# A change to a kernel

A Trainium2 kernel in raw Bass. Each change is traced through the code before it is run; then its result is given, and at the end why.

## The kernel

This version passes the check below. Parts that the changes do not touch are left out, as marked.

~~~python
from contextlib import ExitStack
import numpy as np
import concourse.bass as bass
from concourse import mybir
F32 = mybir.dt.float32
BF16 = mybir.dt.bfloat16
I32 = mybir.dt.int32
ALU = mybir.AluOpType
ACT = mybir.ActivationFunctionType
AX_X = mybir.AxisListType.X
RMAX = bass.bass_isa.ReduceOp.max
RADD = bass.bass_isa.ReduceOp.add
P = 128
# ... lines 14 to 25 left out
GI = 4
TI = TG * GI
GE = TG * P
IE = TI * P
# ... lines 30 to 34 left out
LAG_MERGE, LAG_SUM, LAG_FF1, LAG_FF2 = 6, 7, 8, 9
def sweep(eng, lo, hi, peel, rest, body, n=2):
# ... lines 37 to 53 left out
def gps_layer(nc, x, src, dst, W, att_src, att_dst, gnn_bias, Wqkv, Wproj, bproj, ln_g, ln_b, Wg1, bg1, Wg2, bg2,
              wr, br, w1, b1, w2, b2, out, n_nodes):
    NT = x.shape[0] // P
    NI = src.shape[0] // IE
    NG = NI * GI
    KEEP = n_nodes // 2 - 1
    ROWS = NT * P + P
    XC = NT // 7
    with ExitStack() as ctx:
# ... lines 63 to 65 left out
        def S(name):
            if name not in named:
                named[name] = ctx.enter_context(nc.semaphore(name))
            return named[name]
        bank = [ctx.enter_context(nc.psum_tensor(f"bank{n}", [P, 512], F32)) for n in range(8)]
# ... lines 71 to 84 left out
        hotT = sb("hotT", [P, IE], BF16)
        ident = sb("ident", [P, P])
        ones = sb("ones", [P, P])
        iota_row = sb("iota_row", [P, P])
        iota_col = sb("iota_col", [P, 1])
# ... lines 90 to 124 left out
        wts = sb("wts", [P, NT])
# ... lines 126 to 150 left out
        flat_ring = ring[:, :, :].rearrange("p a b -> p (a b)")
# ... lines 152 to 161 left out
        V = nc.vector
        A = nc.scalar
        T = nc.tensor
        def chain(eng, name):
            count = [0]
            def then(ins):
                count[0] += 1
                ins.then_inc(S(name), 1)
            def settle():
                eng.wait_ge(S(name), count[0])
            return then, settle
        with nc.Block() as block:
# ... lines 174 to 200 left out
            def _(sp):
                sp.dma_start(ed_i[:, 0:IE], src.rearrange("(k e) -> k e", e=IE)).then_inc(S("edges_in"), 16)
                sp.dma_start(ed_i[:, IE:2 * IE], dst.rearrange("(k e) -> k e", e=IE)).then_inc(S("edges_in"), 16)
                for o, i in wide:
                    sp.dma_start(o, i).then_inc(S("weights_in"), 16)
                with nc.allow_non_contiguous_dma(reason="small columns"):
                    for o, i in columns:
                        sp.dma_start(o, i).then_inc(S("weights_in"), 16)
                for n in range(7):
                    sp.dma_start(big[:, n * XC:(n + 1) * XC, :],
                                 x.rearrange("(t p) c -> p t c", p=P)[:, n * XC:(n + 1) * XC, :]).then_inc(S(f"x{n}_in"), 16)
                sp.wait_ge(S("breaks_made"), 1)
                for h in range(HEADS):
                    sp.dma_start(brk_d[:, :, h, :], br_f.rearrange("k (g e) -> k g e", g=GI)).then_inc(S("lists_out"), 16)
                sp.wait_ge(S("dloc_made"), 1)
                sp.dma_start(dloc_d, dl_b).then_inc(S("lists_out"), 16)
                sp.wait_ge(S("zeroed"), 1)
                sp.dma_start(adst_d[NT * P:ROWS, :], zero[:, 0:SPLIT // 2].bitcast(BF16)).then_inc(S("zeros_out"), 16)
                sp.wait_ge(S("weights_in"), n_weights)
            @block.gpsimd
            def _(pool):
                pool.iota(iota_i[:, :], pattern=[[1, P]], base=0, channel_multiplier=0).then_inc(S("pool_made"), 1)
                pool.iota(iota_ci[:, :], pattern=[[0, 1]], base=0, channel_multiplier=1).then_inc(S("pool_made"), 1)
# ... lines 224 to 262 left out
            def _(dve):
# ... lines 264 to 271 left out
                V.tensor_scalar(ident[:, :], iota_row[:, :], iota_col[:, 0:1], None, ALU.is_equal).then_inc(S("ident_made"), 1)
# ... lines 273 to 283 left out
                V.tensor_copy(dl_b.rearrange("k (g j p) -> k g j p", g=GI, j=TG), dl_f.rearrange("k (g p j) -> k g j p", g=GI, j=TG)).then_inc(S("dloc_made"), 1)
# ... lines 285 to 354 left out
            def _(act):
                for n in range(2):
                    act.wait_ge(S("root_asked"), n + 1)
                    e = xs[:, 0, 192:192 + NT]
                    A.activation(e, e, ACT.Sqrt).then_inc(S("root_made"), 1)
            @block.tensor
            def _(pe):
                pe.wait_ge(S("ident_made"), 1)
                pe.wait_ge(S("lists_made"), 1)
                for n, lists in enumerate((ed_f[:, 0:IE], dl_f, br_f)):
                    for half in range(2):
                        if n:
                            pe.wait_ge(S("lists_copied"), 2 * n - 1 + half)
                        for q in range(8 * half, 8 * half + 8):
                            at = lists.rearrange("k (g p j) -> k g p j", g=GI, j=TG)[:, q // TG, :, q % TG]
                            mm = T.transpose(bank[2 + half][:, (q % 8) * NI:(q % 8 + 1) * NI], at, ident[0:NI, 0:NI])
                        mm.then_inc(S("lists_turned"), 1)
                pe.wait_ge(S("lnb_spread"), CT)
                for t in range(CT):
                    mm = T.matmul(bank[0][:, 0:GH], sc[:, 0, t * P:(t + 1) * P], wa_s[:, t, C + 2 * HEADS:WA],
                                  start=(t == 0), stop=(t == CT - 1))
                mm.then_inc(S("lnb_used"), 1)
        gate_cols = slice(C + 2 * HEADS, WA)
        feat = parts[:, :, :, :].rearrange("p u a b -> p u (a b)")
        with nc.Block() as block:
            @block.sync
            def _(sp):
                def clear(t):
                    sp.dma_start(parts_d[:, bass.ds(t * P, P), :].rearrange("n p c -> p n c"),
                                 zero[:, 0:SW].unsqueeze(1).to_broadcast([P, 2, SW])).then_inc(S("zeros_out"), 16)
# ... lines 385 to 401 left out
            @block.vector
            def _(dve):
                def first(i, u):
                    if not known_below(i, 2):
                        dve.wait_ge(S("turned"), i - 1)
                    V.tensor_scalar(xs[:, u, :], big[:, bass.ds(i, 1), :].rearrange("p a c -> p (a c)"),
                                    mean[:, bass.ds(i, 1)], rstd[:, bass.ds(i, 1)], ALU.subtract,
# ... lines 409 to 436 left out
                def body(i, u):
                    if not isinstance(i, int) or i + 1 < NT:
                        second(i + 1, 1 - u)
                    if not isinstance(i, int) or i + 2 < NT:
# ... lines 441 to 449 left out
            @block.scalar
            def _(act):
                def keep_turned(i, u):
                    act.wait_ge(S("turn_copied"), i + 1)
                    A.activation(xnT[:, bass.ds(i, 1), :].rearrange("p a c -> p (a c)"), sa[:, u, :],
                                 ACT.Copy).then_inc(S("xnT_kept"), 1)
                def body(i, u):
                    if not isinstance(i, int) or i + 1 < NT:
                        keep_turned(i + 1, 1 - u)
                    act.wait_ge(S("keys_done"), i + 1)
                    A.activation(big[:, bass.ds(i, 1), :].rearrange("p a c -> p (a c)"), bank[4 + u][:, 0:C],
                                 ACT.Identity, bias=padneg[:, bass.ds(i, 1)]).then_inc(S("keys_kept"), 1)
                    act.wait_ge(S("hid_asked"), i + 1)
                    if not known_below(i, 2):
                        act.wait_ge(S("hid_turned"), i - 1)
                    A.activation(sd[:, u, 0:GH], sc[:, u, 0:GH], ACT.Gelu).then_inc(S("hid_made"), 1)
                keep_turned(0, 0)
                sweep(act, 0, NT, 4, 3, body)
            @block.tensor
            def _(pe):
                def turn(i, u):
# ... lines 471 to 473 left out
                    for t in range(CT):
                        mm = T.transpose(bank[u][:, t * P:(t + 1) * P], xs[:, u, t * P:(t + 1) * P], ident[:, :])
                    mm.then_inc(S("turned"), 1)
                def products(i, u):
# ... lines 478 to 480 left out
                    for t in range(CT):
                        mm = T.matmul(bank[2 + u][:, 0:WA], sa[:, u, t * P:(t + 1) * P], wa_s[:, t, :],
# ... lines 483 to 486 left out
                    for t in range(CT):
                        mm = T.matmul(bank[4 + u][:, 0:C], sa[:, u, t * P:(t + 1) * P], wk_s[:, t, :],
                                      start=(t == 0), stop=(t == CT - 1))
                    mm.then_inc(S("keys_done"), 1)
                def hidden(i, u):
# ... lines 492 to 494 left out
                    T.matmul(bank[6 + u][0:GH, 0:P], sd[:, u, 0:GH], ident[:, :], start=True, stop=True).then_inc(S("hid_turned"), 1)
                def body(i, u):
                    if not isinstance(i, int) or i + 1 < NT:
# ... lines 498 to 514 left out
        with nc.Block() as block:
            @block.gpsimd
            def _(pool):
                pool.partition_all_reduce(cmax, rmax, P, RMAX).then_inc(S("cmax_made"), 1)
                pool.wait_ge(S("order_checked"), 1)
                then, settle = chain(pool, "pool3")
                then(pool.partition_all_reduce(bad[:, 3:4], bad[:, 2:3], P, RADD))
                settle()
                then(pool.tensor_scalar(bad[0:1, 0:1], bad[0:1, 3:4], 1.0, None, ALU.min))
                settle()
                then(pool.tensor_copy(bad_i[:, :], bad[0:1, 0:1]))
                then(pool.tensor_scalar(g_tmp, g_first, -1.0, float(NT * P), ALU.mult, ALU.add))
                settle()
                then(pool.tensor_scalar(g_tmp, g_tmp, bad[0:1, 0:1], None, ALU.mult))
                settle()
                then(pool.tensor_tensor(g_tmp, g_tmp, g_first, ALU.add))
                settle()
                then(pool.tensor_copy(write_i[:, :], g_tmp))
                settle()
            @block.sync
            def _(sp):
                sp.wait_ge(S("adst_split"), 3)
                with nc.allow_non_contiguous_dma(reason="small rows"):
                    sp.dma_start(adst_d[0:NT * P, :].rearrange("(t p) c -> p t c", p=P), adst_p[:, :, :]
                                 ).then_inc(S("adst_out"), 16)
                sp.wait_ge(S("adst_out"), 16)
                sp.wait_ge(S("zeros_out"), 16 * (NT + 2))
            @block.vector
            def _(dve):
                then, settle = chain(dve, "dve3")
                for u in range(2):
                    V.tensor_copy(idx[:, u, :], srcT[:, u, :]).then_inc(S("idx_made"), 1)
                then(V.tensor_reduce(bad[0:NI, 0:1], rises, AX_X, ALU.add))
                then(V.tensor_reduce(bad[0:1, 1:2], g_viol, AX_X, ALU.add))
                settle()
                V.tensor_tensor(bad[:, 2:3], bad[:, 0:1], bad[:, 1:2], ALU.add).then_inc(S("order_checked"), 1)
                then(V.scalar_tensor_tensor(less_mean[:, :], mean[:, :], -1.0, rstd[:, :], ALU.mult, ALU.mult))
                for n in range(3):
                    part = adst_p[:, :, n * HEADS:(n + 1) * HEADS]
                    V.tensor_copy(part, adst_s[:, :, :]).then_inc(S("adst_split"), 1)
                    if n < 2:
                        dve.wait_ge(S("adst_split"), n + 1)
                        then(V.tensor_tensor(adst_s[:, :, :], adst_s[:, :, :], part, ALU.subtract))
                        settle()
# ... lines 559 to 562 left out
        def every_tile(eng, body):
            with eng.If(eng.value_load(bad_i[0:1, 0:1], min_val=0, max_val=1) > 0):
                body(0)
                with eng.Fori(1, NI * TI) as i:
                    body(i)
        with nc.Block() as block:
            @block.sync
            def _(sp):
                def body(i):
                    if not known_below(i, 1):
                        sp.wait_ge(S("gen_put"), 16 * i)
                    with nc.allow_non_contiguous_dma(reason="a column of indices"):
                        for n, a in enumerate((src, dst)):
                            sp.dma_start(gen_i[:, n:n + 1], a.rearrange("(t p) -> t p", p=P)[bass.ds(i, 1), :]
                                         .rearrange("a p -> p a")).then_inc(S("gen_in"), 16)
                every_tile(sp, body)
            @block.gpsimd
            def _(pool):
                def body(i):
                    made, put, new = number(pool, i + 1), number(pool, 16 * i), number(pool, i + 1)
                    pool.wait_ge(S("idx_made"), 2)
                    pool.wait_ge(S("gen_clamped"), made)
                    if not known_below(i, 1):
                        pool.wait_ge(S("gen_put"), put)
                    for to, table, n in ((g_rows[:, 0:AW], feat_d, 0), (g_dst, adst_d, 2), (g_held, part_d[0], 2)):
                        pool.indirect_dma_start(out=to, out_offset=None, in_=table,
                                                in_offset=bass.IndirectOffsetOnAxis(ap=gen_i[:, n:n + 1], axis=0)
                                                ).then_inc(S("gen_rows"), 16)
                    pool.wait_ge(S("idx_made"), 2)
                    pool.wait_ge(S("gen_new"), new)
                    pool.indirect_dma_start(out=part_d[0], out_offset=bass.IndirectOffsetOnAxis(ap=gen_i[:, 2:3], axis=0),
                                            in_=g_new, in_offset=None).then_inc(S("gen_put"), 16)
                every_tile(pool, body)
            @block.tensor
            def _(pe):
                def body(i):
                    pe.wait_ge(S("gen_spread"), 5 * i + 1)
                    T.matmul(bank[0][:, 0:P], g_spread[:, 0, :], ident[:, :], start=True, stop=True
                             ).then_inc(S("gen_turned"), 1)
                    pe.wait_ge(S("gen_spread"), 5 * i + 5)
                    for h in range(HEADS):
                        mm = T.matmul(bank[1][:, h * P:(h + 1) * P], g_spread[:, h, :], ident[:, :], start=True, stop=True)
                    mm.then_inc(S("gen_turned"), 1)
                    pe.wait_ge(S("gen_scaled"), 2 * i + 2)
                    T.matmul(bank[2][:, 0:AW], g_same, g_rows[:, 0:AW], start=True, stop=True).then_inc(S("gen_summed"), 1)
                every_tile(pe, body)
            @block.scalar
            def _(act):
                def body(i):
                    act.wait_ge(S("gen_asked"), 2 * i + 2)
                    A.activation(m[:, 32:40], m[:, 24:32], ACT.Exp).then_inc(S("gen_exp"), 1)
                every_tile(act, body)
            @block.vector
            def _(dve):
                steps_of_tile = [0]
                def body(i):
                    count = [0]
                    def then(ins):
                        count[0] += 1
                        ins.then_inc(S("gen_dve"), 1)
                    def settle():
                        dve.wait_ge(S("gen_dve"), steps_of_tile[0] * i + count[0])
# ... lines 625 to 627 left out
                    then(V.tensor_scalar(m[:, 0:1], m[:, 0:1], float(ROWS - 1), None, ALU.min))
                    settle()
                    V.tensor_copy(gen_i[:, 2:3], m[:, 0:1]).then_inc(S("gen_clamped"), 1)
                    V.tensor_scalar(g_spread[:, 0, :], ones[:, :], m[:, 0:1], None, ALU.mult).then_inc(S("gen_spread"), 1)
                    dve.wait_ge(S("gen_turned"), 2 * i + 1)
                    then(V.tensor_scalar(g_same, bank[0][:, 0:P], m[:, 0:1], None, ALU.is_equal))
                    settle()
                    then(V.tensor_scalar(g_pen, g_same, 1.0, BIG, ALU.subtract, ALU.mult))
                    dve.wait_ge(S("gen_rows"), 48 * i + 48)
                    then(V.tensor_reduce(m[:, 4:8], g_dst.rearrange("p (n h) -> p h n", n=3), AX_X, ALU.add))
# ... lines 638 to 642 left out
                    for h in range(HEADS):
                        V.tensor_scalar(g_spread[:, h, :], ones[:, :], m[:, 4 + h:5 + h], None, ALU.mult
                                        ).then_inc(S("gen_spread"), 1)
                    dve.wait_ge(S("gen_turned"), 2 * i + 2)
                    then(V.tensor_tensor(g_max, bank[1][:, :].rearrange("p (h n) -> p h n", h=HEADS),
                                         g_pen.unsqueeze(1).to_broadcast([P, HEADS, P]), ALU.add))
                    then(V.tensor_scalar(m[:, 12:13], g_held[:, SW - 1:SW], 1.0, BIG, ALU.subtract, ALU.mult))
                    settle()
                    then(V.tensor_reduce(m[:, 8:12], g_max, AX_X, ALU.max))
# ... lines 652 to 655 left out
                    V.tensor_tensor(m[:, 24:28], m[:, 16:20], m[:, 20:24], ALU.subtract).then_inc(S("gen_asked"), 1)
                    V.tensor_tensor(m[:, 28:32], m[:, 4:8], m[:, 20:24], ALU.subtract).then_inc(S("gen_asked"), 1)
# ... lines 658 to 660 left out
                    V.tensor_tensor(feats, feats, m[:, 36:40].unsqueeze(2).to_broadcast([P, HEADS, HD]), ALU.mult
                                    ).then_inc(S("gen_scaled"), 1)
                    then(V.tensor_tensor(g_new[:, 0:C].rearrange("p (h d) -> p h d", h=HEADS),
                                         g_held[:, 0:C].rearrange("p (h d) -> p h d", h=HEADS),
                                         m[:, 32:36].unsqueeze(2).to_broadcast([P, HEADS, HD]), ALU.mult))
# ... lines 666 to 673 left out
        bk_e, bk_t, bk_m, bk_o = bank[0], bank[1], bank[4], bank[5]
        MCOL = TI * SPLIT
        slot = [slice(u * TI, (u + 1) * TI) for u in range(2)]
        def tile(a, i):
            return a[:, bass.ds(i, 1), :].rearrange("p a c -> p (a c)")
        def by_head(a):
            return a.rearrange("p (h d) -> p h d", h=HEADS)
        def steps(eng, parts_of_body):
            loop_from = LAG_FF2 + 2 + (LAG_FF2 % 2)
            def body(k, u):
                for lo, hi, f in parts_of_body:
                    if (lo <= k < hi) if isinstance(k, int) else hi > loop_from:
                        f(k - lo, (u - lo) % 2)
            for k in range(loop_from):
                body(k, k % 2)
            loop_to = NI - 2 - NI % 2
            with eng.Fori(loop_from // 2, loop_to // 2) as half:
                for u in range(2):
                    body(half * 2 + u, u)
            for k in range(loop_to, NT + LAG_FF2):
                body(k, k % 2)
        CHUNKS = [(0, 12)] + [(n, n + 4) for n in range(12, 44, 4)] + [(44, NT)]
# ... lines 696 to 707 stand in the diff
                def fill(k, u):
                    for g in range(GI):
                        made, used = number(pool, k + 1), None
                        if not known_below(k, 2):
                            used = number(pool, GI * (k - 2) + g + 1)
                        pool.wait_ge(S("idx_made"), 2)
                        if g == 0:
                            pool.wait_ge(S("idx_made"), made)
                        if used is not None:
# ... lines 717 to 722 stand in the diff
                    return sp.value_load(base_i[0:1, bass.ds(k * GI + g, 1)], min_val=0, max_val=n_nodes - 1)
                def prefetch(k, u):
                    if not known_below(k, 1):
                        sp.wait_ge(S("hotT_made"), k)
                    sp.dma_start(dlb[:, :], dloc_d[bass.ds(k, 1), :].to_broadcast([P, IE])).then_inc(S("dlb_in"), 16)
                    first = [base(k, g) for g in range(GI)]
                    if not known_below(k, 2):
                        sp.wait_ge(S("scores_done"), k - 1)
                    for g in range(GI):
# ... lines 732 to 742 left out
                def windows(k, u):
                    for g in range(GI):
                        first = sp.value_load(write_i[0:1, bass.ds(k * GI + g, 1)], min_val=0, max_val=NT * P)
                        sp.wait_ge(S("sums_kept"), GI * k + g + 1)
# ... lines 747 to 750 left out
                def load_node(i, u):
                    upto = i + LAG_MERGE - 1
                    upto = number(sp, 32 * (min(upto, NI) if isinstance(i, int) else upto))
# ... lines 754 to 773 left out
                def context(k, u):
                    lo, hi = CHUNKS[k]
                    sweep(sp, lo + 4 if lo else 0, min(hi + 4, NT), 0 if lo else 4, 0, load_again, n=4)
# ... lines 777 to 784 left out
                steps(sp, [CONTEXT_A(context), MERGE(load_node), (0, NI - 1, ahead), WINDOWS(windows), CONTEXT_B(context),
                           (0, NI - 1, breaks_ahead)])
            @block.vector
            def _(dve):
                keys = lambda i: big[:, bass.ds(i, 1), :].rearrange("p a c -> p (a c)")
                def less(i):
                    V.tensor_tensor(keys(i), keys(i), cmax, ALU.subtract).then_inc(S("keys_less"), 1)
                def context_tile(i, u):
                    if not isinstance(i, int) or i + 2 < NT:
# ... lines 794 to 798 left out
                def context(k, u):
                    lo, hi = CHUNKS[k]
                    sweep(dve, lo, hi, 2 if lo == 0 else 0, 3 if hi == NT else 0, context_tile)
                def fold(k, u):
                    then, settle = chain(dve, "dve_fold")
# ... lines 804 to 831 left out
                def one_hots(k, u):
                    dve.wait_ge(S("dlb_in"), 16 * k + 16)
                    if not known_below(k, 1):
                        dve.wait_ge(S("scores_done"), k)
                    V.tensor_scalar(hotT[:, :], dlb[:, :], iota_col[:, 0:1], None, ALU.is_equal
                                    ).then_inc(S("hotT_made"), 1)
                def hots_ahead(k, u):
                    one_hots(k + 1, 1 - u)
                def edge_hot(k, g):
                    if not known_below(k, 1):
                        dve.wait_ge(S("sums_done"), GI * (k - 1) + g + 1)
                    tiles = slice(g * TG, (g + 1) * TG)
                    V.tensor_tensor(hot[:, tiles, :], iota_row[:, :].unsqueeze(1).to_broadcast([P, TG, P]),
                                    dlocT[:, bass.ds(k, 1), tiles].rearrange("p a q -> p (a q)").unsqueeze(2)
                                    .to_broadcast([P, TG, P]), ALU.is_equal).then_inc(S("hot_made"), 1)
                def edge_hots(k, u):
                    for g in range(GI):
                        edge_hot(k, g)
                def merge_weights(i, u):
                    m = mg[:, u, :]
                    dve.wait_ge(S(f"node_in{u}"), 24 * (i - u) + 48)
                    V.tensor_scalar(m[:, 0:2], parts[:, u, :, SW - 1], 1.0, BIG, ALU.subtract, ALU.mult
                                    ).then_inc(S("merge_steps"), 1)
                    dve.wait_ge(S("merge_steps"), 8 * i + 1)
                    V.tensor_tensor(m[:, 2:10].rearrange("p (n h) -> p n h", n=2), parts[:, u, :, C + HEADS:C + 2 * HEADS],
                                    m[:, 0:2].unsqueeze(2).to_broadcast([P, 2, HEADS]), ALU.add).then_inc(S("merge_steps"), 1)
# ... lines 858 to 860 left out
                    V.tensor_tensor(m[:, 14:22].rearrange("p (n h) -> p n h", n=2),
                                    m[:, 2:10].rearrange("p (n h) -> p n h", n=2),
                                    m[:, 10:14].unsqueeze(1).to_broadcast([P, 2, HEADS]), ALU.subtract
                                    ).then_inc(S("merge_asked"), 1)
                def scores(k, u):
                    to = lk[:, u, :, :].rearrange("p j x -> p (j x)")
                    dve.wait_ge(S("scores_done"), k + 1)
                    V.tensor_reduce(to.rearrange("p (q h) -> p q h", h=HEADS),
                                    bk_e[:, 0:MCOL].rearrange("p (q n h) -> p q h n", n=3, h=HEADS), AX_X, ALU.add
                                    ).then_inc(S("dst_summed"), 1)
                    for g in range(GI):
                        dve.wait_ge(S(f"rows_in{u}{g}"), 32 * (k - u) + 64)
                    if not (isinstance(k, int) and k + 2 >= NI):
# ... lines 874 to 878 left out
                    four = lk[:, u, :, :].rearrange("p j (g h) -> p j g h", g=GI)
                    V.tensor_tensor(four, four, ring[:, slot[u], C:C + HEADS].rearrange("p (g j) h -> p j g h", g=GI),
# ... lines 881 to 893 left out
                def differences(k, u):
# ... lines 895 to 897 left out
                    V.tensor_tensor(diff[:, :, :].rearrange("p j x -> p (j x)"),
                                    lk[:, u, :, :].rearrange("p j x -> p (j x)"), bk_e[:, MCOL:MCOL + TG * TI],
                                    ALU.subtract).then_inc(S("diff_made"), 1)
                    last = lastT[:, bass.ds(k, 1), :].rearrange("p a q -> p (a q)")
                    V.tensor_tensor(ring[:, slot[u], C + HEADS:C + 2 * HEADS].rearrange("p (g j) h -> p j g h", g=GI),
                                    bk_e[:, MCOL:MCOL + TG * TI].rearrange("p (j g h) -> p j g h", j=TG, g=GI),
                                    last.rearrange("p (g j) -> p j g", g=GI).unsqueeze(3)
                                    .to_broadcast([P, TG, GI, HEADS]), ALU.mult).then_inc(S("maxcol_made"), 1)
# ... lines 906 to 908 left out
                def messages(k, u):
                    dve.wait_ge(S("ex_made"), k + 1)
                    for g in range(GI):
                        rows = ring[:, u * TI + g * TG:u * TI + (g + 1) * TG, :]
                        feats = rows[:, :, 0:C].rearrange("p q (h d) -> p q h d", h=HEADS)
                        V.tensor_tensor(feats, feats, rows[:, :, C:C + HEADS].unsqueeze(3)
                                        .to_broadcast([P, TG, HEADS, HD]), ALU.mult).then_inc(S("scaled"), 1)
                def merge(i, u):
# ... lines 917 to 924 left out
                    V.scalar_tensor_tensor(m[:, 42:46], m[:, 38:42], 0.0, m[:, 38:42], ALU.is_equal, ALU.add
# ... lines 926 to 929 left out
                    V.tensor_tensor(two(m[:, 50:58]), two(m[:, 22:30]), m[:, 46:50].unsqueeze(1)
                                    .to_broadcast([P, 2, HEADS]), ALU.mult).then_inc(S("merge_steps"), 1)
                    dve.wait_ge(S("merge_steps"), 8 * i + 8)
                    for n, to in enumerate((sa[:, u, :], parts[:, u, 1, 0:C])):
                        V.tensor_tensor(by_head(to), by_head(parts[:, u, n, 0:C]),
                                        m[:, 50 + 4 * n:54 + 4 * n].unsqueeze(2).to_broadcast([P, HEADS, HD]), ALU.mult
# ... lines 936 to 940 left out
                def normed(i, u):
# ... lines 942 to 944 left out
                    V.tensor_scalar(xn2, sd[:, u, :], bn[:, u, 6:7], bn[:, u, 9:10], ALU.subtract, ALU.mult
                                    ).then_inc(S("xn2_made"), 1)
                    dve.wait_ge(S("xn2_made"), i + 1)
                    if not known_below(i, 1):
                        dve.wait_ge(S("routed"), i)
# ... lines 950 to 953 left out
                    V.tensor_tensor(wts[:, bass.ds(i, 1)], mg[:, u, 60:61], padneg[:, bass.ds(i, 1)], ALU.add
                                    ).then_inc(S("routed"), 1)
                def sums(i, u):
# ... lines 957 to 962 left out
                    dve.wait_ge(S("gnn_added"), i + 1)
                    V.tensor_tensor(sd[:, u, :], sd[:, u, :], xs[:, u, :], ALU.add).then_inc(S("x1_made"), 1)
                    dve.wait_ge(S("x1_made"), i + 1)
                    V.bn_stats(bn[:, u, 0:6], sd[:, u, :]).then_inc(S("bn_made"), 1)
                    dve.wait_ge(S("idx_made"), 2)
                    dve.wait_ge(S("bn_made"), i + 1)
                    V.bn_aggr(bn[:, u, 6:8], bn[:, u, 0:6]).then_inc(S("var_made"), 1)
                V.memset(exp_sum, 0.0).then_inc(S("exp_zeroed"), 1)
# ... lines 971 to 981 stand in the diff
                    act.wait_ge(S("keys_less"), i + 1)
                    keys = big[:, bass.ds(i, 1), :].rearrange("p a c -> p (a c)")
                    A.activation(keys, keys, ACT.Exp).then_inc(S("keys_exp"), 1)
                    if not isinstance(i, int) or i + 1 < NT:
                        renorm(i + 1, (u + 1) % 4)
                def renorm(i, u):
                    if not known_below(i, 2):
# ... lines 989 to 992 left out
                def context(k, u):
                    lo, hi = CHUNKS[k]
                    sweep(act, lo, hi, 4 if lo == 0 else 0, 1 if hi == NT else 0, context_tile, n=4)
                def exps(k, u):
                    act.wait_ge(S("diff_made"), k + 1)
                    A.activation(ring[:, slot[u], C:C + HEADS].rearrange("p (g j) h -> p j g h", g=GI),
                                 diff[:, :, :].rearrange("p j (g h) -> p j g h", g=GI), ACT.Exp).then_inc(S("ex_made"), 1)
# ... lines 1000 to 1007 left out
                def keep_one(k, g):
                    act.wait_ge(S("sums_done"), GI * k + g + 1)
                    if not (known_below(k, 1) and g < 2):
                        act.wait_ge(S(f"window_out{g % 2}"), 16 * (2 * k + g // 2))
                    A.activation(wout[:, g % 2, :], bank[2 + g % 2][:, 0:SW], ACT.Copy).then_inc(S("sums_kept"), 1)
                def keep_first(k, u):
                    keep_one(k, 0)
                def keep_others(k, u):
                    for g in range(1, GI):
# ... lines 1017 to 1040 left out
                context(0, 0)
                steps(act, [CONTEXT_A(context), FF1(inverse_root), WINDOWS(keep_first), MERGE(merge_exp), WINDOWS(keep_others),
                            MERGE(gates), FF1(keep_turned), CONTEXT_B(context), EDGES(exps), FF1(hidden)])
            @block.tensor
            def _(pe):
                def context_tile(i, u):
                    pe.wait_ge(S("keys_exp"), i + 1)
                    pe.wait_ge(S("renormed"), i + 1)
                    s, e = known_below(i, 1), isinstance(i, int) and i == NT - 1
                    for t in range(CT):
                        mm = T.matmul(bank[4 + t][:, 0:C], sc[:, u, t * P:(t + 1) * P],
                                      big[:, bass.ds(i, 1), :].rearrange("p a c -> p (a c)"), start=s, stop=e)
                    mm.then_inc(S("context_added"), 1)
                def context(k, u):
                    lo, hi = CHUNKS[k]
                    sweep(pe, lo, hi, 2 if lo == 0 else 0, 2 if hi == NT else 0, context_tile)
                def fold(k, u):
                    pe.wait_ge(S("exp_added"), NT)
                    T.matmul(bank[6][0:1, 0:C], ones[:, 0:1], exp_sum, start=True, stop=True).then_inc(S("exp_summed"), 1)
                    pe.wait_ge(S("totals_kept"), 1 + CT)
                    for t in range(CT):
                        mm = T.matmul(bank[7][:, t:t + 1], totals[:, t * P:(t + 1) * P], ones[0:1, 0:1], start=True, stop=True)
                    mm.then_inc(S("sums_turned"), 1)
                    pe.wait_ge(S("wqv_in"), 32)
                    for t in range(CT):
                        for c in range(CT):
                            mm = T.matmul(bank[6][:, t * P:(t + 1) * P], sc[:, c, t * P:(t + 1) * P],
                                          feat[:, c, t * P:(t + 1) * P], start=(c == 0), stop=(c == CT - 1))
                        mm.then_inc(S("context_made"), 1)
                    for t in range(CT):
                        for c in range(CT):
                            mm = T.transpose(bank[4 + t][:, c * P:(c + 1) * P], wq_s[:, c, t * P:(t + 1) * P], ident[:, :])
# ... lines 1073 to 1075 left out
                    for c in range(CT):
                        for t in range(CT):
                            mm = T.matmul(bank[7][:, c * C + t * P:c * C + (t + 1) * P], sa[:, t, c * P:(c + 1) * P],
                                          xs[:, 0, t * P:(t + 1) * P], start=True, stop=True)
                    mm.then_inc(S("folded"), 1)
                def mixer(i, u):
# ... lines 1082 to 1085 left out
                    for t in range(CT):
                        for c in range(CT):
                            mm = T.matmul(bk_m[:, t * P:(t + 1) * P], wqc_s[:, c, t * P:(t + 1) * P],
# ... lines 1089 to 1094 left out
                    for t in range(CT):
                        mm = T.matmul(bk_m[:, C + t * P:C + (t + 1) * P], wg2_s[:, t * P:(t + 1) * P], hidT[:, u, :],
                                      start=True, stop=True)
                    mm.then_inc(S("gate_done"), 1)
                def scores(k, u):
# ... lines 1100 to 1103 left out
                    for g in range(GI):
                        for j in range(TG):
                            q = j * GI + g
                            mm = T.matmul(bk_e[:, q * SPLIT:(q + 1) * SPLIT], hotT[:, (g * TG + j) * P:(g * TG + j + 1) * P],
                                          stat[:, u, g, :], start=True, stop=True)
                    mm.then_inc(S("scores_done"), 1)
                def turn_scores(k, u):
                    pe.wait_ge(S("leaky_made"), k + 1)
                    if isinstance(k, int) and k <= LAG_SUM:
# ... lines 1113 to 1116 left out
                    for j in range(TG):
                        mm = T.transpose(bk_t[0:TI, :].rearrange("r (e j) -> r j e", j=TG)[:, j, :], lk[:, u, j, :],
                                         ident[:, :])
                    mm.then_inc(S("scores_turned"), 1)
                def turn_maxima(k, u):
                    pe.wait_ge(S("max_made"), k + 1)
                    for j in range(TG):
                        mm = T.matmul(bk_e[:, MCOL + j * TI:MCOL + (j + 1) * TI],
# ... lines 1125 to 1127 left out
                def ff2(i, u):
# ... lines 1129 to 1131 left out
                    for m in range(FT):
                        mm = T.matmul(bk_o[:, 0:C], hT[:, m, :], w2_s[:, m, :], start=(m == 0), stop=(m == FT - 1))
# ... lines 1134 to 1140 left out
                def window_sums(k, u, groups):
                    for g in groups:
                        pe.wait_ge(S("hot_made"), GI * k + g + 1)
                        pe.wait_ge(S("scaled"), GI * k + g + 1)
                        if not (known_below(k, 1) and g < 2):
                            pe.wait_ge(S("sums_kept"), GI * k + g - 1)
                        for j in range(TG):
                            q = u * TI + g * TG + j
                            mm = T.matmul(bank[2 + g % 2][:, 0:SW], hot[:, g * TG + j, :], ring[:, q, 0:SW],
                                          start=(j == 0), stop=(j == TG - 1))
                        mm.then_inc(S("sums_done"), 1)
                def project(i, u):
# ... lines 1153 to 1155 left out
                    if not (isinstance(i, int) and i + LAG_SUM >= NI):
                        pe.wait_ge(S("forth_made"), i + LAG_SUM + 1)
                    for t in range(CT):
                        mm = T.matmul(bk_t[:, 0:C], sc[:, u, t * P:(t + 1) * P], wproj_s[:, t, :],
                                      start=(t == 0), stop=(t == CT - 1))
                    mm.then_inc(S("proj_done"), 1)
                def turn_normed(i, u):
# ... lines 1163 to 1165 left out
                    for t in range(CT):
                        mm = T.transpose(bank[7][:, t * P:(t + 1) * P], xn2[:, t * P:(t + 1) * P], ident[:, :])
                    mm.then_inc(S("xn2_turned"), 1)
                def ff1(i, u):
                    pe.wait_ge(S("xn2T_kept"), i + 1)
                    for m in range(FT):
                        if m % 4 == 0 and not known_below(i, 1):
                            pe.wait_ge(S("gelu_made"), FT * (i - 1) + m + 4)
                        for t in range(CT):
# ... lines 1175 to 1276 stand in the diff
            @block.sync
            def _(sp):
                to = out.rearrange("(t p) c -> p t c", p=P)
                for n in range(7):
                    sp.wait_ge(S("result_made"), (n + 1) * XC)
                    sp.dma_start(to[:, n * XC:(n + 1) * XC, :], xnT[:, n * XC:(n + 1) * XC, :]).then_inc(S("result_out"), 16)
                sp.wait_ge(S("result_out"), 16 * 7)
_INS = ["x", "src", "dst", "L0_gnn_W", "L0_gnn_att_src", "L0_gnn_att_dst", "L0_gnn_bias", "L0_mix_Wqkv",
# ... lines 1285 to 1307 left out
~~~

## The check

Each version is built for the chip and then run in the instruction-level simulator with its race detector on. The run must end, and the outputs must be finite and agree with the reference within bounds. A version can fail by a data race, a semaphore race, a deadlock, NaN or inf, wrong values, a read of memory that it has not written, or a refusal by the build. The simulator fills memory that was never written with NaN and refuses most reads of bytes that still belong to an earlier tile. The race detector takes semaphore waits and drains, with what follows from them, as order. Queue order serves between TensorE's matmuls and transposes, except in the row-tile case below; on another engine it does not order a compute instruction's write after an earlier compute instruction's read, whatever the distance. It also counts as data races, when nothing orders them, two engines on one PSUM bank and 32-partition quadrant, reads included; two matmuls from different row tiles of one tiling mode into one bank and quadrant; and two Pool instructions in which different Q7 cores both read or both write the same 16 partitions, the cores being counted from each operand's start partition. A wait on an engine's compute instruction covers its earlier compute instructions. Most reads of SBUF or PSUM bytes last written under another tensor's name are refused, padding included.

## Change 1, to the kernel above

~~~diff
--- before.py
+++ after.py
@@ -696,12 +696,26 @@
         CONTEXT_A = lambda f: (0, 5, lambda k, u: f(2 * k + 1, u))
         CONTEXT_B = lambda f: (0, 4, lambda k, u: f(2 * k + 2, u))
         FOLD = lambda f: (5, 6, f)
+        ROUNDS = 8
+        SEARCH = [lambda f, k=NT + LAG_FF1 - 1 + n: (k, k + 1, f) for n in range(2)]
+        DIGITS = [0, 2, ROUNDS]
         EDGES = lambda f: (0, NI, f)
         WINDOWS = lambda f: (1, NI + 1, f)
         MERGE = lambda f: (LAG_MERGE, NT + LAG_MERGE, f)
         SUM = lambda f: (LAG_SUM, NT + LAG_SUM, f)
         FF1 = lambda f: (LAG_FF1, NT + LAG_FF1, f)
         FF2 = lambda f: (LAG_FF2, NT + LAG_FF2, f)
+        tail = flat_ring[:, 0:64 * P].rearrange("p (a b) -> p a b", b=P)
+        lower, jtab = tail[:, 0, :], tail[:, 1, 0:15].bitcast(I32)
+        v_s = tail[:, 2, 0:NT]
+        cmp_s = tail[:, 4:12, :].rearrange("p a b -> p (a b)")[:, 0:15 * NT].rearrange("p (j t) -> p j t", j=15)
+        cand = tail[:, 12, 0:15]
+        cnt = tail[:, 13, 0:15]
+        one = lambda n: tail[:, 14, n:n + 1]
+        t_bits, sign, want, dig, more, thr, need = (one(n) for n in range(7))
+        dig_i = one(8)
+        eq_s, gt_s, pre_s, off_s, sel_s = (tail[:, 16 + n, 0:NT] for n in range(5))
+        tot_s = tail[:, 21, 0:NT]
         with nc.Block() as block:
             @block.gpsimd
             def _(pool):
@@ -717,6 +731,9 @@
                             pool.wait_ge(S("sums_done"), used)
                         gather(pool, u, g)
                 steps(pool, [EDGES(fill)])
+                pool.wait_ge(S("scores_done"), NI)
+                pool.iota(hotT[:, 0:30].bitcast(I32), pattern=[[1, 15]], base=1, channel_multiplier=0
+                          ).then_inc(S("digits_made"), 1)
             @block.sync
             def _(sp):
                 def base(k, g):
@@ -971,11 +988,83 @@
                 dve.wait_ge(S("exp_zeroed"), 1)
                 less(0)
                 less(1)
+                then, settle = chain(dve, "dve5")
+                n_counts = [0]
+                def total():
+                    settle()
+                    V.tensor_copy(off_s[:, 0:1], cnt[:, 0:1]).then_inc(S("counted"), 1)
+                    n_counts[0] += 1
+                    dve.wait_ge(S("totalled"), n_counts[0])
+                    return bank[(n_counts[0] - 1) % 2]
+                def find_sign(k, u):
+                    dve.wait_ge(S("sums_done"), GI * NI)
+                    dve.wait_ge(S("routed"), NT)
+                    then(V.tensor_scalar(lower, iota_row[:, :], iota_col[:, 0:1], None, ALU.is_gt))
+                    then(V.memset(cnt, 0.0))
+                    settle()
+                    then(V.tensor_scalar(sel_s, wts[:, :], 0.0, 0.0, ALU.is_ge, ALU.add, accum_out=cnt[:, 0:1]))
+                    b = total()
+                    then(V.tensor_scalar(dig, b[:, 0:1], float(KEEP), None, ALU.is_ge))
+                    settle()
+                    then(V.tensor_scalar(sign, dig, 2.0, -1.0, ALU.mult, ALU.add))
+                    then(V.tensor_scalar(want, dig, float(2 * KEEP - NT * P - 1), float(NT * P + 1 - KEEP), ALU.mult, ALU.add))
+                    settle()
+                    then(V.tensor_scalar(v_s, wts[:, :], sign, None, ALU.mult))
+                    then(V.memset(t_bits, 0.0))
+                    dve.wait_ge(S("digits_made"), 1)
+                def find_digits(lo, hi):
+                    for r in range(lo, hi):
+                        shift = 28 - 4 * r
+                        J = 7 if r == 0 else 15
+                        settle()
+                        then(V.tensor_scalar(jtab, hotT[:, 0:30].bitcast(I32), shift, None, ALU.logical_shift_left))
+                        settle()
+                        then(V.tensor_tensor(cand[:, 0:J].bitcast(I32), jtab[:, 0:J], t_bits.bitcast(I32).to_broadcast([P, J]),
+                                             ALU.bitwise_or))
+                        settle()
+                        then(V.tensor_tensor(cmp_s[:, 0:J, :], v_s.unsqueeze(1).to_broadcast([P, J, NT]),
+                                             cand[:, 0:J].unsqueeze(2).to_broadcast([P, J, NT]), ALU.is_ge))
+                        settle()
+                        then(V.tensor_reduce(cnt[:, 0:J], cmp_s[:, 0:J, :], AX_X, ALU.add))
+                        b = total()
+                        then(V.tensor_scalar(sel_s[:, 0:J], b[:, 0:J], want, 0.0, ALU.is_ge, ALU.add, accum_out=dig))
+                        settle()
+                        then(V.tensor_scalar(dig_i.bitcast(I32), dig, float(1 << shift), None, ALU.mult))
+                        settle()
+                        then(V.tensor_tensor(t_bits.bitcast(I32), t_bits.bitcast(I32), dig_i.bitcast(I32), ALU.bitwise_or))
+                def select(k, u):
+                    settle()
+                    then(V.tensor_tensor(thr, t_bits, sign, ALU.mult))
+                    settle()
+                    then(V.tensor_scalar(gt_s, wts[:, :], thr, 0.0, ALU.is_gt, ALU.add, accum_out=cnt[:, 0:1]))
+                    V.tensor_scalar(eq_s, wts[:, :], thr, None, ALU.is_equal).then_inc(S("ties_made"), 1)
+                    b = total()
+                    then(V.tensor_scalar(need, b[:, 0:1], -1.0, float(KEEP), ALU.mult, ALU.add))
+                    dve.wait_ge(S("ties_counted"), 1)
+                    then(V.tensor_copy(tot_s, bank[3][:, 0:NT]))
+                    then(V.memset(sel_s, 0.0))
+                    settle()
+                    then(V.tensor_tensor_scan(pre_s, tot_s, sel_s, 0.0, ALU.add, ALU.add))
+                    settle()
+                    then(V.tensor_tensor(pre_s, pre_s, tot_s, ALU.subtract))
+                    settle()
+                    then(V.tensor_tensor(pre_s, pre_s, bank[2][:, 0:NT], ALU.add))
+                    settle()
+                    then(V.tensor_scalar(pre_s, pre_s, need, None, ALU.is_lt))
+                    settle()
+                    then(V.tensor_tensor(pre_s, pre_s, eq_s, ALU.mult))
+                    settle()
+                    then(V.tensor_tensor(sel_s, pre_s, gt_s, ALU.add))
+                    settle()
+                    then(V.tensor_tensor(sel_s, sel_s, wts[:, :], ALU.mult))
+                    settle()
                 one_hots(0, 0)
                 context(0, 0)
                 steps(dve, [CONTEXT_A(context), WINDOWS(messages), SUM(products), EDGES(scores), MERGE(merge_weights), FF1(normed),
                             MERGE(merge), EDGES(maxima), CONTEXT_B(context), EDGES(edge_hots), FF2(outputs), EDGES(differences),
-                            (0, NI - 1, hots_ahead), SUM(sums), FOLD(fold)])
+                            (0, NI - 1, hots_ahead), SUM(sums), FOLD(fold),
+                            SEARCH[0](find_sign), *(SEARCH[n](lambda k, u, n=n: find_digits(DIGITS[n], DIGITS[n + 1]))
+                                                    for n in range(2)), SEARCH[1](select)])
             @block.scalar
             def _(act):
                 def context_tile(i, u):
@@ -1175,102 +1264,23 @@
                             mm = T.matmul(bank[6 + m // 4][:, (m % 4) * P:(m % 4 + 1) * P], w1_s[:, t, m * P:(m + 1) * P],
                                           xn2T[:, t * P:(t + 1) * P], start=(t == 0), stop=(t == CT - 1))
                         mm.then_inc(S("ff1_done"), 1)
+                def totals_of(lo, hi):
+                    for n in range(lo, hi):
+                        pe.wait_ge(S("counted"), n + 1)
+                        T.matmul(bank[n % 2][:, 0:15], ones[:, :], cnt, start=True, stop=True).then_inc(S("totalled"), 1)
+                def ties(k, u):
+                    pe.wait_ge(S("ties_made"), 1)
+                    pe.wait_ge(S("sums_kept"), GI * NI)
+                    T.matmul(bank[2][:, 0:NT], lower, eq_s, start=True, stop=True)
+                    T.matmul(bank[3][:, 0:NT], ones[:, :], eq_s, start=True, stop=True).then_inc(S("ties_counted"), 1)
                 context(0, 0)
                 steps(pe, [CONTEXT_A(context), EDGES(scores), WINDOWS(first_sums), MERGE(mixer), WINDOWS(other_sums), EDGES(turn_scores),
-                           CONTEXT_B(context), FF2(ff2), FF1(turn_normed), EDGES(turn_maxima), SUM(project), FF1(ff1), FOLD(fold)])
-        ROUNDS = 8
-        tail = flat_ring[:, 0:64 * P].rearrange("p (a b) -> p a b", b=P)
-        lower, jtab = tail[:, 0, :], tail[:, 1, 0:15].bitcast(I32)
-        v_s = tail[:, 2, 0:NT]
-        cmp_s = tail[:, 4:12, :].rearrange("p a b -> p (a b)")[:, 0:15 * NT].rearrange("p (j t) -> p j t", j=15)
-        cand = tail[:, 12, 0:15]
-        cnt = tail[:, 13, 0:15]
-        one = lambda n: tail[:, 14, n:n + 1]
-        t_bits, sign, want, dig, more, thr, need = (one(n) for n in range(7))
-        dig_i = one(8)
-        eq_s, gt_s, pre_s, off_s, sel_s = (tail[:, 16 + n, 0:NT] for n in range(5))
-        tot_s = tail[:, 21, 0:NT]
-        n_steps = ROUNDS + 2
+                           CONTEXT_B(context), FF2(ff2), FF1(turn_normed), EDGES(turn_maxima), SUM(project), FF1(ff1), FOLD(fold),
+                           SEARCH[0](lambda k, u: totals_of(0, 1 + DIGITS[1])),
+                           SEARCH[1](lambda k, u: totals_of(1 + DIGITS[1], ROUNDS + 2)), SEARCH[1](ties)])
         with nc.Block() as block:
-            @block.gpsimd
-            def _(pool):
-                pool.iota(hotT[:, 0:30].bitcast(I32), pattern=[[1, 15]], base=1, channel_multiplier=0
-                          ).then_inc(S("digits_made"), 1)
-            @block.tensor
-            def _(pe):
-                for n in range(n_steps):
-                    pe.wait_ge(S("counted"), n + 1)
-                    T.matmul(bank[n % 2][:, 0:15], ones[:, :], cnt, start=True, stop=True).then_inc(S("totalled"), 1)
-                pe.wait_ge(S("ties_made"), 1)
-                T.matmul(bank[2][:, 0:NT], lower, eq_s, start=True, stop=True)
-                T.matmul(bank[3][:, 0:NT], ones[:, :], eq_s, start=True, stop=True).then_inc(S("ties_counted"), 1)
             @block.vector
             def _(dve):
-                then, settle = chain(dve, "dve5")
-                n_counts = [0]
-                def total():
-                    settle()
-                    V.tensor_copy(off_s[:, 0:1], cnt[:, 0:1]).then_inc(S("counted"), 1)
-                    n_counts[0] += 1
-                    dve.wait_ge(S("totalled"), n_counts[0])
-                    return bank[(n_counts[0] - 1) % 2]
-                then(V.tensor_scalar(lower, iota_row[:, :], iota_col[:, 0:1], None, ALU.is_gt))
-                then(V.memset(cnt, 0.0))
-                settle()
-                then(V.tensor_scalar(sel_s, wts[:, :], 0.0, 0.0, ALU.is_ge, ALU.add, accum_out=cnt[:, 0:1]))
-                b = total()
-                then(V.tensor_scalar(dig, b[:, 0:1], float(KEEP), None, ALU.is_ge))
-                settle()
-                then(V.tensor_scalar(sign, dig, 2.0, -1.0, ALU.mult, ALU.add))
-                then(V.tensor_scalar(want, dig, float(2 * KEEP - NT * P - 1), float(NT * P + 1 - KEEP), ALU.mult, ALU.add))
-                settle()
-                then(V.tensor_scalar(v_s, wts[:, :], sign, None, ALU.mult))
-                then(V.memset(t_bits, 0.0))
-                dve.wait_ge(S("digits_made"), 1)
-                for r in range(ROUNDS):
-                    shift = 28 - 4 * r
-                    J = 7 if r == 0 else 15
-                    settle()
-                    then(V.tensor_scalar(jtab, hotT[:, 0:30].bitcast(I32), shift, None, ALU.logical_shift_left))
-                    settle()
-                    then(V.tensor_tensor(cand[:, 0:J].bitcast(I32), jtab[:, 0:J], t_bits.bitcast(I32).to_broadcast([P, J]),
-                                         ALU.bitwise_or))
-                    settle()
-                    then(V.tensor_tensor(cmp_s[:, 0:J, :], v_s.unsqueeze(1).to_broadcast([P, J, NT]),
-                                         cand[:, 0:J].unsqueeze(2).to_broadcast([P, J, NT]), ALU.is_ge))
-                    settle()
-                    then(V.tensor_reduce(cnt[:, 0:J], cmp_s[:, 0:J, :], AX_X, ALU.add))
-                    b = total()
-                    then(V.tensor_scalar(sel_s[:, 0:J], b[:, 0:J], want, 0.0, ALU.is_ge, ALU.add, accum_out=dig))
-                    settle()
-                    then(V.tensor_scalar(dig_i.bitcast(I32), dig, float(1 << shift), None, ALU.mult))
-                    settle()
-                    then(V.tensor_tensor(t_bits.bitcast(I32), t_bits.bitcast(I32), dig_i.bitcast(I32), ALU.bitwise_or))
-                settle()
-                then(V.tensor_tensor(thr, t_bits, sign, ALU.mult))
-                settle()
-                then(V.tensor_scalar(gt_s, wts[:, :], thr, 0.0, ALU.is_gt, ALU.add, accum_out=cnt[:, 0:1]))
-                V.tensor_scalar(eq_s, wts[:, :], thr, None, ALU.is_equal).then_inc(S("ties_made"), 1)
-                b = total()
-                then(V.tensor_scalar(need, b[:, 0:1], -1.0, float(KEEP), ALU.mult, ALU.add))
-                dve.wait_ge(S("ties_counted"), 1)
-                then(V.tensor_copy(tot_s, bank[3][:, 0:NT]))
-                then(V.memset(sel_s, 0.0))
-                settle()
-                then(V.tensor_tensor_scan(pre_s, tot_s, sel_s, 0.0, ALU.add, ALU.add))
-                settle()
-                then(V.tensor_tensor(pre_s, pre_s, tot_s, ALU.subtract))
-                settle()
-                then(V.tensor_tensor(pre_s, pre_s, bank[2][:, 0:NT], ALU.add))
-                settle()
-                then(V.tensor_scalar(pre_s, pre_s, need, None, ALU.is_lt))
-                settle()
-                then(V.tensor_tensor(pre_s, pre_s, eq_s, ALU.mult))
-                settle()
-                then(V.tensor_tensor(sel_s, pre_s, gt_s, ALU.add))
-                settle()
-                then(V.tensor_tensor(sel_s, sel_s, wts[:, :], ALU.mult))
-                settle()
                 for t in range(NT):
                     V.scalar_tensor_tensor(xnT[:, t, :], big[:, t, :], sel_s[:, t:t + 1], xnT[:, t, :], ALU.mult, ALU.add
                                            ).then_inc(S("result_made"), 1)
~~~

### Trace

**Step 1. Hunks in order.**
- Hunk 1 adds `ROUNDS`, `SEARCH`, `DIGITS` and moves the views of `flat_ring` (`lower`, `jtab`, `cmp_s`, `cnt`, `tot_s` and others) above the pipelined block.
- Hunk 2 puts the Pool `iota` into `hotT` after `steps(pool, ...)`, behind a new wait on `scores_done` at `NI`.
- Hunk 3 puts `find_sign`, `find_digits` and `select` on VectorE, appended to its `steps` list. It uses semaphores `dve5`, `counted`, `totalled`, `digits_made`, `ties_made`, `ties_counted` and reads banks 0 to 3.
- Hunk 4 puts `totals_of` and `ties` on TensorE's `steps` list (banks 0 to 3) and adds a wait on `sums_kept`.
- The same hunk removes the Pool, TensorE and search parts of the last block and keeps only the `result_made` loop on VectorE.

**Step 2. Where the new steps sit.** `SEARCH` is `(k, k + 1, f)` with `k=NT + LAG_FF1 - 1 + n`, and `LAG_FF1` is 8. So `SEARCH[0]` is `(NT+7, NT+8, f)` and `SEARCH[1]` is `(NT+8, NT+9, f)`. The last unrolled range of `steps` is `range(loop_to, NT + LAG_FF2)`, which ends at k = NT+8. Both entries are therefore reached once in the unrolled tail. `normed` of the last tile is at k = NT+7, earlier in the VectorE list than `find_sign`, so `dve.wait_ge(S("routed"), NT)` would be met there.

**Step 3. What `steps` does with them earlier.** The test is `if (lo <= k < hi) if isinstance(k, int) else hi > loop_from:`. `loop_from = LAG_FF2 + 2 + (LAG_FF2 % 2)` = 9 + 2 + 1 = 12.
- First trips, k = 0 to 11 as Python integers: `NT+7 <= k` is false, so nothing of the search is emitted.
- Middle, `with eng.Fori(loop_from // 2, loop_to // 2) as half`, with `body(half * 2 + u, u)`: k is a loop expression, not an int. The test reduces to `hi > loop_from`.
- Last trips, integers from `loop_to`: the exact range applies.

Question: does the middle form keep the search out? `hi` is NT+8 or NT+9. `CHUNKS` ends in `(44, NT)`, so NT exceeds 44 and `hi` is above 52. 52 > 12 is true, and `lo` is not tested. So `f` is called for both `SEARCH` entries while the loop body is being traced, for u = 0 and u = 1.

The older entries are safe under this test. `CONTEXT_A` has hi 5, `CONTEXT_B` hi 4 and `FOLD` hi 6, all refused. All entries with a larger `hi` have `lo` at most 9, below 12. `SEARCH` is the only one with a late `lo`.

**Step 4. Does the loop run at all?** `loop_to = NI - 2 - NI % 2`, and the loop covers k = 12 to loop_to − 1. NI's value comes from a shape and is not printed. Its range would be empty only for NI of 15 or less. `load_node` of tile i asks for windows up to a count of `min(i + LAG_MERGE - 1, NI)`, which pairs the first i + 5 edge groups with node tile i, so NI is of NT's order, near 49. For NI = 49, loop_to = 46 and `half` runs 6 to 22. The loop runs.

**Step 5. The first loop trip on VectorE, k = 12.** The list is walked in order; after `SUM(sums)` comes `find_sign`, which ignores its `k`. It issues `dve.wait_ge(S("sums_done"), GI * NI)`, 196 for NI = 49. Who increments it? `window_sums` on TensorE, once per group: `mm.then_inc(S("sums_done"), 1)`. `WINDOWS` has lo 1, so in step 12 it treats k = 11 and `sums_done` ends at 4 · 12 = 48. To go on, step 13 on TensorE needs `scaled` and `hot_made` for k = 12, which `messages` and `edge_hots` on VectorE issue in step 13 and step 12 respectively. `messages` of step 13 lies behind the stopped wait. So `sums_done` stays at 48 or less against 196.

**Step 6. TensorE in the same trip.** Its list ends with `totals_of(0, 1 + DIGITS[1])`, that is `pe.wait_ge(S("counted"), 1)`. `counted` is incremented only by `V.tensor_copy(off_s[:, 0:1], cnt[:, 0:1])` in `total()`, after the wait of step 5. TensorE therefore stops at k = 12 too. The cycle is VectorE waiting on `sums_done` from TensorE and TensorE waiting on `counted` from VectorE. The Trainium skill's page on hangs names an unsatisfiable set of dependencies or semaphore waits as a usual kernel-level cause of one.

Could another engine break it? Pool's `fill` waits on `sums_done` for its slots, and its iota waits on `scores_done` at NI, both beyond step 12. ScalarE has no search entry, but it waits on products of the other two. None of them increments `sums_done` or `counted`.

**Step 7. Does anything fail earlier?** Before k = 12 the search emits nothing, so steps 0 to 11 are as before. The new trace-time code inside the loop uses no `k`, and `n_counts` and `dve5` are Python integers, so tracing it raises nothing visible. The operands are legal: `tensor_scalar`, `tensor_tensor` and `tensor_tensor_scan` have at most one PSUM tensor input, such as `bank[2][:, 0:NT]` beside `pre_s`, and Pool's iota writes SBUF. The repeated semaphore targets in the loop would be wrong on a second trip, but that trip is never reached.

**Step 8. The remaining places, as if emitted only in the tail.** `lower` and `cnt` overlay the ring; `find_sign` waits for all `sums_done`, which covers the last ring reads of `window_sums`. Pool's iota on `hotT` waits for the last `scores_done`, which covers the last stationary reads of `hotT`. Banks 2 and 3 in `ties` wait on `sums_kept` at `GI * NI`, which covers ScalarE's reads. Bank 1 was last written by `project` at k = NT+6, before the search on the same TensorE queue; its readers in `sums` are partly left out. These places hold no fault that the printed lines show.

**Step 9. Weighing.** The symbolic branch of `steps` tests only `hi`, so the search enters the dynamic loop. At its first trip VectorE waits for `GI * NI` sums with at most 48 possible, and TensorE waits for a count VectorE has not given. This holds on every schedule. The forecast is a deadlock, met before any output is written. The remaining doubt is the unprinted NI.

Verdict before the run: it deadlocks (chance of passing: 4 in 100).

### Result

The version deadlocked.

~~~text
DeadlockException: Deadlock detected!
simulate(): machine quiescent with 40 timeline(s) still parked — deadlock:
  Core 0: PE waits for DVE, DVE waits for PE.
  The program has branches, so an instruction said to be still to come may never run.
  Core 0: PE is stuck at I-9665 (Matmult, kernel.py:1270): counted (Sem244) is 0 and must be >= 1. DVE I-6215 (TensorCopy, k
~~~

## Trying a fix

Steps 3, 5 and 6 found this: in the cut message PE is stuck at kernel.py:1270 with `counted` at 0, needing 1, and waits for DVE, as DVE waits for PE. The symbolic branch of `steps` must test `lo` too; one line there serves both engines.

~~~diff
--- before.py
+++ after.py
@@ -683,5 +683,5 @@
             def body(k, u):
                 for lo, hi, f in parts_of_body:
-                    if (lo <= k < hi) if isinstance(k, int) else hi > loop_from:
+                    if (lo <= k < hi) if isinstance(k, int) else lo <= loop_from < hi:
                         f(k - lo, (u - lo) % 2)
             for k in range(loop_from):
~~~

Both `SEARCH` ranges start far above 12 and leave the dynamic loop, while every older range still in it starts at 9 or lower and is kept. The search is then emitted once, in the tail, where `totals_of` and `total()` pair 3 and 7 counts. The risk is a race with a left-out reader of bank 0 or 1 or of the ring, formerly covered by the block's end. The printed waits cover the known readers. Chance of passing: 86 in 100.

The patched version passed the check.

The run confirms that the search builds and completes in the integer tail, with no race found there; the patched version was not run on a chip. The patch cures the fault and gives up none of the change or its overlap. The new test still does not compare `hi` with `loop_to`: an entry that ended inside the loop's range would run too long. No printed range does that.

## Why change 1 failed

The rule comes from the code: the `Fori` body is one traced text for all its trips, so an entry may stand in it only if its range covers them all. The old test looked only at the range's end. The kernel passed before the change because every entry with `hi` above 12 had `lo` of at most 9, and the search stood in a block of its own.

A chip would hang as well: by the code the waits cannot be met, a cause the Trainium skill's page on hangs names.

The trace in hindsight. Step 3 decided it, by taking the loop's test literally; steps 5 and 6 gave the cycle. Step 6 is inexact in one detail: TensorE's list does not end with `totals_of(0, 1 + DIGITS[1])`, because the two `SEARCH[1]` entries follow it, but that call's first wait is the one that stops TensorE. NI's value in step 4 was inferred from `load_node`; the deadlock settles that the loop is traced and runs. Step 8 rests partly on left-out readers of bank 1; the patched version closes that doubt for the check, not for a chip.

To carry over. When work is added to a software-pipelined schedule, check that every entry traced into the dynamic loop has a range that covers all the loop's trips, at its start as well as at its end.
